# A change to a kernel

A Trainium2 kernel in raw Bass for eight cores. Each change is traced through the code before it is run; then its result is given, and at the end why.

## The inputs

From the reference program:

~~~python
kernel_name = 'mk_seq_postln_d1_jaxref_2048_860b9f'
def setup_inputs(seed: int = 0):
    np.random.seed(seed)
    _w = jnp.asarray
    def _L0_attn_setup():
        import jax, jax.numpy as jnp
        import numpy as np
        D_INNER = 2048
        D_STATE = 16
        DT_RANK = 128
        BATCH = 2
        SEQLEN = 2048
        key = jax.random.key(seed)
        ks = jax.random.split(key, 5)
        x = jax.random.normal(ks[0], (BATCH, SEQLEN, D_INNER), dtype=jnp.float32)
        x_proj_w = jax.random.normal(ks[1], (DT_RANK + 2 * D_STATE, D_INNER), dtype=jnp.float32) * (1.0 / np.sqrt(D_INNER))
        dt_proj_w = jax.random.normal(ks[2], (D_INNER, DT_RANK), dtype=jnp.float32) * (1.0 / np.sqrt(DT_RANK))
        dt_proj_b = jax.random.normal(ks[3], (D_INNER,), dtype=jnp.float32) * 0.1
        a_init = jnp.broadcast_to(jnp.arange(1, D_STATE + 1, dtype=jnp.float32)[None, :], (D_INNER, D_STATE))
        A_log = jnp.log(a_init)
        D_param = jnp.ones((D_INNER,), dtype=jnp.float32)
        return {'x': x, 'x_proj_w': x_proj_w, 'dt_proj_w': dt_proj_w, 'dt_proj_b': dt_proj_b, 'A_log': A_log, 'D_param': D_param}
    _L0_attn_in = _L0_attn_setup()
    def _L0_ffn_setup():
        import jax, jax.numpy as jnp
        import numpy as np
        EPS = 1e-07
        CURVATURE = 1.0
        MAX_NORM_RATIO = 0.99
        B, L, N, K = (4, 2048, 2048, 2048)
        def _ternary_init(key, n, k):
            rand = jax.random.normal(key, (n, k), dtype=jnp.float32)
            threshold = 0.5 * jnp.mean(jnp.abs(rand))
            return jnp.where(rand > threshold, 1.0, jnp.where(rand < -threshold, -1.0, 0.0)).astype(jnp.float32)
        key = jax.random.key(seed)
        kx, kw = jax.random.split(key)
        x = jax.random.normal(kx, (B, L, N), dtype=jnp.float32)
        weight = _ternary_init(kw, N, K)
        scale = jnp.full((K,), 1.0 / np.sqrt(N), dtype=jnp.float32)
        return {'x': x, 'weight': weight, 'scale': scale}
    _L0_ffn_in = _L0_ffn_setup()
    _d = {
        "L0_attn_x": _L0_attn_in["x"],
        "L0_attn_x_proj_w": _L0_attn_in["x_proj_w"],
        "L0_attn_dt_proj_w": _L0_attn_in["dt_proj_w"],
        "L0_attn_dt_proj_b": _L0_attn_in["dt_proj_b"],
        "L0_attn_A_log": _L0_attn_in["A_log"],
        "L0_attn_D_param": _L0_attn_in["D_param"],
        "L0_ffn_weight": _L0_ffn_in["weight"],
        "L0_ffn_scale": _L0_ffn_in["scale"],
    }
    _x0 = _d["L0_attn_x"]
    _d["L0_attn_x"] = jax.random.normal(jax.random.fold_in(jax.random.key(seed), 1), (8, 2048, 2048), dtype=_x0.dtype)
    del _x0
    return _d
~~~

## The kernel

This version passes the check below. Parts that the changes do not touch are left out, as marked.

~~~python
import numpy as np
import ml_dtypes
import concourse.bass as bass
import concourse.mybir as mybir
from concourse.bass_utils import run_bass_kernel_spmd
from contextlib import ExitStack
F32 = mybir.dt.float32
BF16 = mybir.dt.bfloat16
AF = mybir.ActivationFunctionType
ALU = mybir.AluOpType
L = 2048
DM = 2048
NST = 16
TL = 512
NCH = L // TL
NDT = DM // 128
NKT = 16
NTB = TL // 128
NP = NST // 2
STEPS = NDT * NP
NK = NCH * STEPS
NJ = NCH * NDT
END = NK + STEPS
EPS_LN = 1e-5
EPS_F = 1e-7
MAXN = 0.99
RD = 1.0 / DM
SEMS = (
# ... lines 29 to 35 left out
    "a_exp", "d1_add", "d0", "a0", "carry", "zero_col", "bc_ev", "du_ev", "sp_exp", "sp_ln", "dae", "st_ev",
    "r_ev", "mhi_ev", "mean_ev", "mrow_ev", "chi_ev", "cw_ev", "e_ev", "srr", "see", "see_v",
    "arow", "fe", "sq", "lnq", "rq",
    "nmr", "o_ev", "o_ev_v",
    "a_neg", "diag_d", "diag_h", "diag", "diag_c", "scan", "row", "row_t", "r2", "r2_t",
    "cmul", "u_h", "u",
)
TP = (1, 3, 5)
GP = (0, 2, 4, 6, 7)
NTP = len(TP)
LAST = NCH - 1
S_MEAN = 10
S_MROW = 18
S_FFN = 13
S_RT = 13
S_SRR = ((48, 52, 56, 60), (52, 54, 56, 60))
S_VAR = 62
S_SEE = ((71, 74, 77, 80), (74, 76, 78, 80))
S_V2 = (82, 83)
S_R2 = ((89, 98, 107, 116), (90, 91, 92, 93))
FFN_STEP = 5
S_BC = 90
S_DU = 106
S_XQ = (20, 30, 44, 74)
S_CAST = 4
S_SUM = 14
SUM_GAP = 7
NH = 2
LAG = 7
NR = 26
NG = 5
ROWS = ("m2", "srd", "var", "ve", "epse", "v2r", "v2", "num", "a", "w1", "d",
        "f1", "o", "om", "f2", "ff")
PER_TB = ("nm0", "nm", "mm", "bq")
PER_TB_LAST = ("nm", "mm", "bq")
AROWS = ("lnve", "rs2", "lv", "v", "w", "ld", "rd", "lo", "ro")
def n_row(c, name, tb=None):
    per = PER_TB if c < LAST else PER_TB_LAST
    base = c * (len(ROWS) + NTB * len(PER_TB)) if c < LAST else 0
    if tb is None:
        return base + ROWS.index(name) + 1
    return base + len(ROWS) + tb * len(per) + per.index(name) + 1
def n_arow(c, name):
    return c * len(AROWS) + AROWS.index(name) + 1
def n_a2(c, tb):
    return c * NTB + tb + 1
def r2_step(c, tb):
    return S_R2[c == LAST][tb]
def r2_at(k, after):
    for c in range(NCH):
        for tb in range(NTB):
            if (c + 1) * STEPS + r2_step(c, tb) + after == k:
                return c, tb
    return None
def ffn_at(st):
    n = st - S_FFN
    return min(max(2 * n, 0, 4 + FFN_STEP * (n - 2)), NKT * (NDT + 1))
def kt_done(kt):
    return next(st for st in range(STEPS) if ffn_at(st) >= 17 * (kt + 1))
def tile_u(j):
    return ("u_h", j + 1) if j < 2 else ("u", j - 1)
def gth(k):
    j, p = divmod(k, NP)
    return j * len(GP) + GP.index(p) + 1
class K:
    def build(s):
# ... lines 102 to 115 left out
        s.wbf_d = dr("wbf", [NKT, 128, NDT, 128], BF16, kind="Internal").ap()
        s.bcscr_d = dr("bcscr", [NP, 2 * TL], BF16, kind="Internal").ap()
        with ExitStack() as ctx:
            def sb(name, shape, dt):
                return ctx.enter_context(nc.sbuf_tensor(name, shape, dt))
            s.c_xpw = sb("c_xpw", [128, NDT, 160], BF16)
            s.c_dtw = sb("c_dtw", [128, DM], BF16)
# ... lines 123 to 127 left out
            s.c_scl = sb("c_scl", [128, NKT], F32)
            s.eye_b = sb("eye_b", [128, 128], BF16)
            s.avg_b = sb("avg_b", [128, 128], BF16)
            s.sel_b = sb("sel_b", [128, 1], BF16)
            s.cw_scl = sb("cw_scl", [128, 1], F32)
            s.state = sb("state", [128, NDT, NST], BF16)
            s.cw = sb("cw", [128, NKT, 128], BF16)
            s.mean_b = sb("mean_b", [128, TL], BF16)
# ... lines 136 to 139 left out
            s.x_b = sb("x_b", [128, 24, TL], BF16)
# ... lines 141 to 144 left out
            s.u_b = sb("u_b", [128, 2, TL], BF16)
# ... lines 146 to 153 left out
            s.r_b = sb("r_b", [128, NR, TL], BF16)
            s.rT = sb("rT", [128, NTB, DM], BF16)
            s.w_sl = sb("w_sl", [128, 2, NDT, 128], BF16)
            s.e_k = sb("e_k", [128, 2, TL], BF16)
            s.eT = sb("eT", [128, NTB, DM], BF16)
            s.r2_b = sb("r2_b", [128, DM], F32)
# ... lines 160 to 165 left out
            pa = ctx.enter_context(nc.psum_tensor("pa", [128, 2048], F32))
            pb = ctx.enter_context(nc.psum_tensor("pb", [128, 2048], F32))
# ... lines 168 to 172 left out
            s.sem = {nm: ctx.enter_context(nc.semaphore(nm)) for nm in SEMS}
# ... lines 174 to 178 left out
            block.vector(s.vector_program)
        return nc
    def x_slot(s, j):
        return s.x_b[:, j % 24, :]
    def r2(s, c, tb):
        return s.r2_late[tb] if c == LAST else s.r2_b[:]
    def t(s, name):
        names = ("mean", "srr", "see", "r2sum", "r2sq", "lnq", "rq", "nmr",
                 "nm", "mm", "bq", "m2", "var", "ve", "epse", "lnve", "rs2",
                 "v2r", "v2", "lv", "v", "w", "num", "a", "d", "ld", "rd",
                 "f1", "o", "om", "lo", "ro", "f2", "ff", "srd", "w1",
                 "nm0")
        return s.tok[:, names.index(name), :]
    def sync_program(s, e):
        S = s.sem
# ... lines 194 to 199 left out
        s.sync_ut(e, 1)
        for p in GP:
            s.sync_crep(e, 0, p)
        for k in range(END):
            c, st = divmod(k, STEPS)
            j, p = divmod(k, NP)
            if c > 0 and st in (2, 3):
                s.load_w(e, c * NKT + st - 2)
            for kt in range(2, NKT):
                if c > 0 and st == kt_done(kt - 2):
                    s.load_w(e, c * NKT + kt)
            if k < NK and p - 1 in TP:
                s.sync_ht(e, j, TP.index(p - 1))
            if p == 3 and 2 <= j + 1 < NJ:
                s.sync_ut(e, j + 1)
            if st == S_BC + 6 and c + 1 < NCH:
                s.sync_bc(e, c + 1)
            if c + 1 < NCH and st - (STEPS - 1) in GP:
                s.sync_crep(e, c + 1, st - (STEPS - 1))
            if 1 <= c < NCH and st + 1 in GP:
                s.sync_crep(e, c, st + 1)
            for g in range(NKT):
                if k == S_SUM - 4 + SUM_GAP * g:
                    s.load_w(e, g)
            if c > 0:
                s.sync_tokens(e, c - 1, st)
            if r2_at(k, 6):
                s.sync_out(e, *r2_at(k, 6))
        e.wait_ge(S["out_st"], NCH * NTB * 16)
    def sync_tokens(s, e, c, st):
        S = s.sem
        i, off = divmod(st - S_RT, 2)
        if off == 0 and 0 <= i < NDT:
            s.sync_rt(e, c, i)
        for kt in range(NKT):
            if st == kt_done(kt):
                n = c * NKT + kt
                e.wait_ge(S["e_ev"], n + 1)
                if kt == 0 and c > 0:
                    e.wait_ge(S["sq"], c * NTB)
                e.dma_start_transpose(
                    out=s.eT[:, :, kt * 128:(kt + 1) * 128],
                    in_=s.e_k[:, n % 2, :]
                ).then_inc(S["et1" if n % 2 else "et0"], 16)
    def sync_out(s, e, c, tb):
        S = s.sem
        row = c * TL + tb * 128
        if c == LAST and tb >= 2:
            e.wait_ge(S["o_ev_v"], tb - 1)
        else:
            e.wait_ge(S["o_ev"], c * NTB + tb + 1)
        e.dma_start(out=s.out_d[row:row + 128, :], in_=s.r2(c, tb)
                    ).then_inc(S["out_st"], 16)
    def sync_ht(s, e, j, w):
        S = s.sem
        k = j * NP + TP[w]
        e.wait_ge(S["scan"], k + 1)
        if j > 0:
            e.wait_ge(S["yt_mm"], (j - 1) * NTP + w + 1)
        e.dma_start_transpose(
            out=s.hT[:, w, :, :],
            in_=s.h[:, TP[w], :, :].rearrange("p n t -> p (n t)")
        ).then_inc(S["ht%d" % w], 16)
    def sync_bc(s, e, c):
        S = s.sem
# ... lines 265 to 276 left out
    def sync_crep(s, e, c, p):
        S = s.sem
        if p == 0:
            e.wait_ge(S["bc_scr"], (c + 1) * 16)
        if c > 0:
            e.wait_ge(S["cmul"], gth(c * STEPS - NP + p))
        e.dma_start(
            out=s.C_rep[:, GP.index(p), :, :].rearrange("q n t -> q (n t)"),
            in_=s.bcscr_d[p:p + 1, :].broadcast_to([128, 2 * TL])
        ).then_inc(S["crep%d" % p], 16)
    def sync_ut(s, e, j):
        S = s.sem
        e.wait_ge(S[tile_u(j)[0]], tile_u(j)[1])
        if j >= 3:
            e.wait_ge(S["b_mm"], (j - 2) * NP)
        e.dma_start_transpose(out=s.uT[:, j % 3, :, :],
                              in_=s.u_b[:, j % 2, :]
                              ).then_inc(S["ut%d" % (j % 3)], 16)
    def sync_rt(s, e, c, i):
        S = s.sem
        e.wait_ge(S["r_ev"], c * NDT + i + 1)
        if i == 0 and c > 0:
            e.wait_ge(S["r2"], c * NTB)
        e.dma_start_transpose(
            out=s.rT[:, :, i * 128:(i + 1) * 128],
            in_=s.r_b[:, (c * NDT + i) % NR, :]).then_inc(S["rt_in"], 16)
    def load_w(s, e, g):
        S = s.sem
        if g < NKT:
            e.wait_ge(S["wc%d" % (g % 2)], (g // 2 + 1) * 16)
        if g >= 2:
            e.wait_ge(S["ffn_mm"], g - 1)
        e.dma_start(out=s.w_sl[:, g % 2, :, :], in_=s.wbf_d[g % NKT]
                    ).then_inc(S["w1" if g % 2 else "w0"], 16)
    def gpsimd_program(s, e):
        S = s.sem
        e.dma_start(out=s.c_xpw[:], in_=s.xpw_d).then_inc(S["xpw_in"], 16)
        for q in range(4):
            s.gpsimd_x(e, 0, q)
        e.dma_start(out=s.c_dtw[:], in_=s.dtw_d).then_inc(S["dtw_in"], 16)
        for p in range(NH, NP):
            s.diag_b(e, 0, p, S["diag"])
        for w in range(NTP):
            s.diag_c(e, 0, w)
        for k in range(NK + S_FFN):
            c, st = divmod(k, STEPS)
            j, p = divmod(k, NP)
            if 0 < k <= NK and (k - 1) % NP in GP:
                s.gpsimd_cmul(e, k - 1)
            if p == 4 and j + 2 < NJ:
                s.tile_u(e, j + 2, S["u"])
            if p == 6 and NDT <= j + 2 < NJ:
                s.gpsimd_carry(e, j + 2)
            for g in range(NKT):
                if k == S_CAST + SUM_GAP * g:
                    if g >= 2:
                        e.wait_ge(S["wc%d" % (g % 2)], g // 2 * 16)
                    e.dma_start(out=s.wbf_d[g], in_=s.wsw_d[g]
                                ).then_inc(S["wc%d" % (g % 2)], 16)
            for q in range(4):
                if c + 1 < NCH and st == S_XQ[q]:
                    s.gpsimd_x(e, c + 1, q)
            if c + 1 < NCH and st >= STEPS - NP:
                s.diag_b(e, c + 1, st - (STEPS - NP), S["diag"])
            if 1 <= c < NCH and st + 1 in TP:
                s.diag_c(e, c, TP.index(st + 1))
            if 1 <= c <= LAST:
                s.token_values(e, c - 1, st, S["row"])
            hit = r2_at(k, 1)
            if hit and hit[0] < LAST:
                s.gpsimd_r2(e, *hit)
    def gpsimd_x(s, e, c, q):
        S = s.sem
        if c * 4 + q >= 6:
            e.wait_ge(S["d_mm"], (c * 4 + q - 6) * 4 + 4)
        j = c * NDT + q * 4
        xin = s.xT_d.rearrange("(dt p) l -> p dt l", p=128)[
            :, q * 4:q * 4 + 4, c * TL:(c + 1) * TL]
        e.dma_start(out=s.x_b[:, j % 24:j % 24 + 4, :], in_=xin
                    ).then_inc(S["xq%d" % q], 16)
    def tile_u(s, e, j, done):
        S = s.sem
        c, dt = divmod(j, NDT)
        e.wait_ge(S["sp_ln"], j + 1)
        if dt % 4 == 0:
            e.wait_ge(S["xq%d" % (dt // 4)], (c + 1) * 16)
        if j >= 2:
            e.wait_ge(S["ut%d" % ((j - 2) % 3)], ((j - 2) // 3 + 1) * 16)
        e.tensor_tensor(s.u_b[:, j % 2, :], s.delta[:, j % 3, :],
                        s.x_slot(j), ALU.mult).then_inc(done, 1)
    def gpsimd_carry(s, e, j):
        S = s.sem
        e.wait_ge(S["a0"], j - NDT + 1)
        e.wait_ge(S["st_ev"], (j - NDT) * 2 + 2)
        if j - NDT >= 3:
            e.wait_ge(S["b_mm"], (j - 2) * NP)
        e.tensor_tensor(
            s.carry[:, j % 3, :], s.a0_f[:],
            s.state[:, j % NDT, :].rearrange("p (q n) -> p q n", n=2)[
                :, :, 1], ALU.mult).then_inc(S["carry"], 1)
    def gpsimd_cmul(s, e, k):
        S = s.sem
        c, st = divmod(k, STEPS)
        p = k % NP
        g = gth(k) - 1
        if st < NP:
            e.wait_ge(S["crep%d" % p], (c + 1) * 16)
        e.wait_ge(S["scan"], k + 1)
        if g >= NG:
            e.wait_ge(S["y_mm"], g - NG + 1)
        e.tensor_tensor(s.g[:, g % NG, :, :], s.h[:, p, :, :],
                        s.C_rep[:, GP.index(p), :, :], ALU.mult
                        ).then_inc(S["cmul"], 1)
    def diag_b(s, e, c, p, done):
        S = s.sem
        e.wait_ge(S["bct_in"], (c + 1) * 16)
        if c > 0:
            e.wait_ge(S["b_mm"], c * STEPS - NP + p + 1)
        e.tensor_tensor(
            s.diagB[:, p, :, :, :],
            s.eye_b[:].unsqueeze(1).unsqueeze(2).broadcast_to(
                [128, NTB, 2, 128]),
            s.bcT[:, :, 2 * p:2 * p + 2].unsqueeze(3).broadcast_to(
                [128, NTB, 2, 128]), ALU.mult).then_inc(done, 1)
    def diag_c(s, e, c, w):
        S = s.sem
        n = NST + 2 * TP[w]
        if c > 0:
            e.wait_ge(S["yt_mm"], (c * NDT - 1) * NTP + w + 1)
        e.tensor_tensor(
            s.diagC[:, w, :, :, :],
            s.eye_b[:].unsqueeze(1).unsqueeze(2).broadcast_to(
                [128, NTB, 2, 128]),
            s.bcT[:, :, n:n + 2].unsqueeze(3).broadcast_to(
                [128, NTB, 2, 128]), ALU.mult).then_inc(S["diag_c"], 1)
    def token_values(s, e, c, st, row):
        S = s.sem
        t = s.t
        tt, ts = e.tensor_tensor, e.tensor_scalar
        def after(name):
            e.wait_ge(row, n_row(c, name))
# ... lines 418 to 447 left out
        if st == S_V2[c == LAST] + 4:
            e.wait_ge(S["arow"], n_arow(c, "rd"))
            tt(t("f1"), t("num"), t("rd"), ALU.mult).then_inc(row, 1)
            after("f1")
            tt(t("o"), t("f1"), t("v"), ALU.mult).then_inc(row, 1)
            after("o")
            ts(t("om"), t("o"), EPS_F, None, ALU.max).then_inc(row, 1)
        if st == S_V2[c == LAST] + 6:
            e.wait_ge(S["arow"], n_arow(c, "ro"))
            ts(t("f2"), t("ro"), MAXN, 1.0, ALU.mult, ALU.min
               ).then_inc(row, 1)
            after("f2")
            tt(t("ff"), t("f1"), t("f2"), ALU.mult).then_inc(row, 1)
    def token_mean(s, e, c, tb, row):
        t = s.t
        tt = e.tensor_tensor
        col = slice(tb, tb + 1)
        e.wait_ge(row, n_row(c, "nm", tb))
        tt(t("mm")[:, col], t("nm")[:, col], t("nm")[:, col], ALU.mult
           ).then_inc(row, 1)
        e.wait_ge(row, n_row(c, "mm", tb))
        tt(t("bq")[:, col], t("epse")[:, col], t("mm")[:, col],
           ALU.subtract).then_inc(row, 1)
    def gpsimd_r2(s, e, c, tb):
        S = s.sem
        t = s.t
        row = S["row"]
        col = slice(tb, tb + 1)
        n = c * NTB + tb
        e.wait_ge(S["fe"], n + 1)
        if n > 0:
            e.wait_ge(S["out_st"], n * 16)
        e.tensor_tensor(s.r2_b[:], s.eT[:, tb, :], s.rT[:, tb, :], ALU.add
                        ).then_inc(S["r2"], 1)
        e.tensor_scalar(t("nm0")[:, col], t("r2sum")[:, col], -RD, None,
                        ALU.mult).then_inc(row, 1)
        e.wait_ge(row, n_row(c, "nm0", tb))
        e.tensor_tensor(t("nm")[:, col], t("nm0")[:, col],
                        t("mean")[:, col], ALU.subtract).then_inc(row, 1)
        s.token_mean(e, c, tb, row)
    def vector_r2(s, e, tb):
        S = s.sem
        t = s.t
        row = S["row_t"]
        col = slice(tb, tb + 1)
        if tb == 0:
            e.wait_ge(row, n_row(LAST, "ff"))
            e.wait_ge(S["out_st"], LAST * NTB * 16)
        e.scalar_tensor_tensor(
            s.r2(LAST, tb), s.eT[:, tb, :], t("ff")[:, col], s.rT[:, tb, :],
            ALU.mult, ALU.add, accum_out=t("r2sum")[:, col]
        ).then_inc(S["r2_t"], 1)
        e.wait_ge(S["r2_t"], tb + 1)
        e.tensor_scalar(t("nm")[:, col], t("r2sum")[:, col], -RD, None,
                        ALU.mult).then_inc(row, 1)
        s.token_mean(e, LAST, tb, row)
    def tensor_program(s, e):
        S = s.sem
# ... lines 506 to 513 left out
        s.dpre_mm(e, 0, s.ps_f(1))
        e.wait_ge(S["bc_ev"], 1)
        s.dpre_mm(e, 1, s.ps_m)
        e.wait_ge(S["const_in"], 80)
        e.wait_ge(S["memsets"], 8)
        e.wait_ge(S["diag_d"], NDT)
        for k in range(-1, END):
            c, st = divmod(k, STEPS)
            j, p = divmod(k, NP)
            if p == 0 and 2 <= j + 2 < NJ:
                s.tensor_dpre(e, j + 2)
            if 0 <= k + 1 < NK:
                s.tensor_b(e, k + 1)
# ... lines 527 to 529 left out
                s.tensor_y(e, k - LAG)
            if (k - LAG) % NP in TP:
                s.tensor_yt(e, k - LAG)
            if k >= 0:
                s.tensor_misc(e, k, c, st)
                s.tensor_ffn(e, k, c, st)
    def bc_mm(s, e, c, dt):
        e.matmul(s.ps_bc, s.c_xpw[:, dt, 128:160], s.x_slot(c * NDT + dt),
                 start=(dt == 0), stop=(dt == NDT - 1)
                 ).then_inc(s.sem["bc_mm"], 1)
    def du_mm(s, e, c, dt, out):
        e.matmul(out, s.c_xpw[:, dt, 0:128], s.x_slot(c * NDT + dt),
                 start=(dt == 0), stop=(dt == NDT - 1)
                 ).then_inc(s.sem["du_mm"], 1)
    def dpre_mm(s, e, j, out):
        dt = j % NDT
        e.matmul(out, s.c_dtw[:, dt * 128:(dt + 1) * 128], s.du_b[:],
                 start=True, stop=True).then_inc(s.sem["dpre_mm"], 1)
    def tensor_dpre(s, e, j):
        S = s.sem
        c, dt = divmod(j - 2, NDT)
        e.wait_ge(S["sp_exp"], j)
        if dt == 2 and c > 0:
            e.wait_ge(S["mean_ev"], c)
        if dt == 3 and c > 0:
            e.wait_ge(S["mrow_ev"], c)
# ... lines 556 to 560 left out
    def tensor_y(s, e, k):
        S = s.sem
# ... lines 563 to 565 left out
        if p == 0 and j > 0:
            e.wait_ge(S["r_ev"], j)
        g = gth(k) - 1
        e.wait_ge(S["cmul"], g + 1)
# ... lines 570 to 576 left out
    def tensor_yt(s, e, k):
        S = s.sem
# ... lines 579 to 585 left out
        for tb in range(NTB):
            for n in range(2):
                mm = e.matmul(s.ps_y[:, tb * 128:(tb + 1) * 128],
                              s.hT[:, w, n * NTB + tb, :],
                              s.diagC[:, w, tb, n, :], start=False,
                              stop=False, skip_group_check=True)
        mm.then_inc(S["yt_mm"], 1)
    def tensor_b(s, e, k):
        S = s.sem
        c = k // STEPS
        j, p = divmod(k, NP)
        if p == 0:
            e.wait_ge(S["ut%d" % (j % 3)], (j // 3 + 1) * 16)
        if j % NDT == 0:
            if c == 0 and p < NH:
# ... lines 601 to 605 left out
        for tb in range(NTB):
# ... lines 607 to 611 left out
            if tb == 0 and c > 0:
                if p == 0:
                    e.wait_ge(S["carry"], j - NDT + 1)
                e.matmul(s.ps_b[:, k % 2, 1, 0:1], s.eye_b[:],
                         s.carry[:, j % 3, p:p + 1], start=False, stop=True,
                         skip_group_check=True)
        mm.then_inc(S["b_mm"], 1)
    def tensor_misc(s, e, k, c, st):
        S = s.sem
        if 1 <= c <= NCH and S_MEAN <= st < S_MEAN + 4:
            if st == S_MEAN:
                e.wait_ge(S["sp_exp"], min(k // NP + 3, NJ))
            for dt in range((st - S_MEAN) * 4, (st - S_MEAN) * 4 + 4):
                j = (c - 1) * NDT + dt
                e.wait_ge(S["r_ev"], j + 1)
                e.matmul(s.ps_m, s.avg_b[:], s.r_b[:, j % NR, :],
                         start=(dt == 0), stop=(dt == NDT - 1)
                         ).then_inc(S["mean_mm"], 1)
        if 1 <= c <= NCH and st == S_MROW:
            e.wait_ge(S["mean_ev"], c)
            e.wait_ge(S["sp_exp"], min(k // NP + 3, NJ))
            for tb in range(NTB):
                e.matmul(s.ps_m[:, tb:tb + 1],
                         s.mean_b[:, tb * 128:(tb + 1) * 128],
                         s.sel_b[:, 0:1], start=True, stop=True,
                         skip_group_check=True).then_inc(S["mrow_mm"], 1)
        if c + 1 < NCH and S_BC <= st < S_BC + 4:
            if st == S_BC:
                e.wait_ge(S["sp_exp"], k // NP + 3)
                for q in range(4):
                    e.wait_ge(S["xq%d" % q], (c + 2) * 16)
            for dt in range((st - S_BC) * 4, (st - S_BC) * 4 + 4):
                s.bc_mm(e, c + 1, dt)
        if c + 1 < NCH and S_DU <= st < S_DU + 4:
            if st == S_DU:
                e.wait_ge(S["sp_exp"], k // NP + 3)
            for dt in range((st - S_DU) * 4, (st - S_DU) * 4 + 4):
                s.du_mm(e, c + 1, dt, s.ps_m)
    def tensor_ffn(s, e, k, c, st):
        S = s.sem
        if c == 0 and st >= S_SUM and (st - S_SUM) % SUM_GAP == 0:
            g = (st - S_SUM) // SUM_GAP
            if g < NKT:
                if g >= 2:
                    e.wait_ge(S["cw_ev"], g - 1)
                e.wait_ge(S["w1" if g % 2 else "w0"], (g // 2 + 1) * 16)
                for dt in range(NDT):
                    mm = e.matmul(s.ps_f(g)[:, 0:128], s.avg_b[:],
                                  s.w_sl[:, g % 2, dt, :], start=(dt == 0),
                                  stop=(dt == NDT - 1))
                    if dt == NDT - 1:
                        mm.then_inc(S["ffn_mm"], 1)
        if not (1 <= c <= NCH and st >= S_FFN):
            return
        for m in range(ffn_at(st), ffn_at(st + 1)):
            kt, i = divmod(m, NDT + 1)
            g = c * NKT + kt
            if i == 0:
                if g - 2 >= NKT:
                    e.wait_ge(S["e_ev"], g - 2 - NKT + 1)
                else:
                    e.wait_ge(S["cw_ev"], NKT)
                e.wait_ge(S["w1" if g % 2 else "w0"], (g // 2 + 1) * 16)
            if i < NDT:
                e.matmul(s.ps_f(g), s.w_sl[:, g % 2, i, :],
                         s.r_b[:, ((c - 1) * NDT + i) % NR, :],
                         start=(i == 0), stop=False)
                continue
            if kt == 0:
                e.wait_ge(S["mean_ev"], c)
            e.matmul(s.ps_f(g), s.cw[:, kt, :], s.mean_b[:], start=False,
                     stop=True).then_inc(S["ffn_mm"], 1)
    def scalar_program(s, e):
        S = s.sem
        act = e.activation
        e.wait_ge(S["const_in"], 80)
        act(s.c_A[:], s.c_A[:], AF.Exp).then_inc(S["a_exp"], 1)
        act(s.c_D1[:], s.c_dp[:], AF.Identity, bias=1.0
            ).then_inc(S["d1_add"], 1)
        s.scalar_bc(e, 0)
        e.wait_ge(S["du_mm"], NDT)
        act(s.du_b[:], s.ps_f(0), AF.Copy).then_inc(S["du_ev"], 1)
        s.scalar_sp_exp(e, 0, s.ps_f(1))
        s.scalar_sp_ln(e, 0)
        s.scalar_sp_exp(e, 1, s.ps_m)
        s.scalar_sp_ln(e, 1)
        e.wait_ge(S["a_neg"], 1)
        e.wait_ge(S["memsets"], 8)
        s.scalar_dae(e, 0)
        s.scalar_dae(e, 1)
        for k in range(END):
            c, st = divmod(k, STEPS)
            j, p = divmod(k, NP)
            if k + 2 < NK:
                s.scalar_dae(e, k + 2)
            if p == 1 and j + 2 < NJ:
                s.scalar_sp_exp(e, j + 2, s.ps_m)
            if p == 2 and j + 2 < NJ:
                s.scalar_sp_ln(e, j + 2)
            if p == 3 and NDT <= j + 2 < NJ:
                s.scalar_first(e, j + 2)
            if p == 1 and 1 <= j <= NJ - NDT:
                s.scalar_state(e, j - 1, 1)
            if p == 5 and j < NJ - NDT:
                s.scalar_state(e, j, 0)
            if p == LAG and 1 <= j <= NJ:
                s.scalar_r(e, j - 1)
            if st == S_BC + 4 and c + 1 < NCH:
                s.scalar_bc(e, c + 1)
            if st == S_DU + 4 and c + 1 < NCH:
                e.wait_ge(S["du_mm"], (c + 2) * NDT)
                e.wait_ge(S["dpre_mm"], (c + 1) * NDT)
                act(s.du_b[:], s.ps_m, AF.Copy).then_inc(S["du_ev"], 1)
            if c == 0 and st >= S_SUM + 2 and (st - S_SUM - 2) % SUM_GAP == 0:
                g = (st - S_SUM - 2) // SUM_GAP
                if g < NKT:
                    e.wait_ge(S["ffn_mm"], g + 1)
                    act(s.cw[:, g, :], s.ps_f(g)[:, 0:128], AF.Copy,
                        scale=s.cw_scl[:, 0:1]).then_inc(S["chi_ev"], 1)
            if c > 0:
                s.scalar_tokens(e, c - 1, st)
            s.scalar_r2(e, k)
    def scalar_bc(s, e, c):
        S = s.sem
        e.wait_ge(S["bc_mm"], (c + 1) * NDT)
        if c > 0:
            e.wait_ge(S["bct_in"], c * 16)
            e.wait_ge(S["bc_scr"], c * 16)
        e.activation(s.bc32[:], s.ps_bc, AF.Copy).then_inc(S["bc_ev"], 1)
    def scalar_sp_exp(s, e, j, src):
        S = s.sem
        e.wait_ge(S["dpre_mm"], j + 1)
        if j >= 3:
            e.wait_ge(S[tile_u(j - 3)[0]], tile_u(j - 3)[1])
            e.wait_ge(S["dae"], (j - 2) * NP)
        dt = j % NDT
        e.activation(s.delta[:, j % 3, :], src, AF.Exp, bias=s.c_dtb[:, dt:dt + 1]
                     ).then_inc(S["sp_exp"], 1)
    def scalar_sp_ln(s, e, j):
        S = s.sem
        e.wait_ge(S["sp_exp"], j + 1)
        e.activation(s.delta[:, j % 3, :], s.delta[:, j % 3, :], AF.Ln, bias=1.0
                     ).then_inc(S["sp_ln"], 1)
    def scalar_dae(s, e, k):
        S = s.sem
# ... lines 757 to 767 left out
    def scalar_first(s, e, j):
        S = s.sem
# ... lines 770 to 782 left out
    def scalar_state(s, e, j, half):
        S = s.sem
        e.wait_ge(S["scan"], j * NP + 4 * half + 4)
        q = 4 * half
        e.activation(
            s.state[:, j % NDT, 2 * q:2 * q + 8],
            s.h[:, q:q + 4, :, TL - 1:TL].rearrange("p q n t -> p (q n t)"),
            AF.Copy).then_inc(S["st_ev"], 1)
    def scalar_r(s, e, j):
        S = s.sem
        e.wait_ge(S["d_mm"], j + 1)
        if j >= NR:
            old = (j - NR) // NDT
            e.wait_ge(S["ffn_mm"], (old + 2) * NKT)
            e.wait_ge(S["rt_in"], (old + 1) * NDT * 16)
        e.activation(s.r_b[:, j % NR, :], s.ps_y, AF.Copy
                     ).then_inc(S["r_ev"], 1)
    def scalar_tokens(s, e, c, st):
        S = s.sem
        act = e.activation
        t = s.t
        def after(name):
            e.wait_ge(S["arow"], n_arow(c, name))
        def after_row(name, tb=None):
            e.wait_ge(S["row" if c < LAST else "row_t"], n_row(c, name, tb))
        if st == S_MEAN + 4:
            e.wait_ge(S["mean_mm"], (c + 1) * NDT)
            e.wait_ge(S["ffn_mm"], (c + 1) * NKT)
            act(s.mean_b[:], s.ps_m, AF.Copy).then_inc(S["mhi_ev"], 1)
        if st == S_MROW + 1:
            e.wait_ge(S["mrow_mm"], (c + 1) * NTB)
            if c > 0:
                e.wait_ge(S["row"], n_row(c - 1, "var"))
            act(t("mean"), s.ps_m[:, 0:NTB], AF.Copy
                ).then_inc(S["mrow_ev"], 1)
        for kt in range(NKT):
            if st == kt_done(kt):
                n = c * NKT + kt
                e.wait_ge(S["ffn_mm"], n + NKT + 1)
                if n >= 2:
                    e.wait_ge(S["et1" if n % 2 else "et0"], n // 2 * 16)
                act(s.e_k[:, n % 2, :], s.ps_f(n), AF.Copy,
                    scale=s.c_scl[:, kt:kt + 1]).then_inc(S["e_ev"], 1)
        for tb in range(NTB):
            col = slice(tb, tb + 1)
            n = c * NTB + tb
            if st == S_SRR[c == LAST][tb]:
                if tb == 0:
                    e.wait_ge(S["rt_in"], (c + 1) * NDT * 16)
                    if c > 0:
                        e.wait_ge(S["out_st"], c * NTB * 16)
# ... lines 834 to 836 left out
                act(s.r2_b[:], s.rT[:, tb, :], AF.Square,
                    accum_out=t("srr")[:, col]).then_inc(S["srr"], 1)
            if st == S_SEE[c == LAST][tb] and not (c == LAST and tb >= 2):
                if tb == 0:
                    e.wait_ge(S["et0"], (c + 1) * NKT // 2 * 16)
                    e.wait_ge(S["et1"], (c + 1) * NKT // 2 * 16)
                    e.wait_ge(S["srr"], (c + 1) * NTB)
                else:
                    e.wait_ge(S["see"], n)
                act(s.r2_b[:], s.eT[:, tb, :], AF.Square,
                    accum_out=t("see")[:, col]).then_inc(S["see"], 1)
        if st == S_VAR + 1:
            after_row("ve")
# ... lines 850 to 865 left out
        if st == S_V2[c == LAST] + 5:
            after_row("om")
            act(t("lo"), t("om"), AF.Ln).then_inc(S["arow"], 1)
            after("lo")
            act(t("ro"), t("lo"), AF.Exp, scale=-1.0).then_inc(S["arow"], 1)
    def scalar_r2(s, e, k):
        S = s.sem
        act = e.activation
        t = s.t
        def after_row(c, name, tb=None):
            e.wait_ge(S["row" if c < LAST else "row_t"], n_row(c, name, tb))
        hit = r2_at(k, 0)
        if hit and hit[0] < LAST:
            c, tb = hit
            after_row(c, "ff")
            act(s.eT[:, tb, :], s.eT[:, tb, :], AF.Copy,
                scale=t("ff")[:, tb:tb + 1],
                accum_out=t("r2sum")[:, tb:tb + 1]).then_inc(S["fe"], 1)
        if r2_at(k, 3):
            s.scalar_r2sq(e, *r2_at(k, 3))
        if r2_at(k, 4):
            c, tb = r2_at(k, 4)
            col = slice(tb, tb + 1)
            n = n_a2(c, tb)
            after_row(c, "bq", tb)
            e.wait_ge(S["sq"], n)
            act(t("lnq")[:, col], t("r2sq")[:, col], AF.Ln, scale=RD,
                bias=t("bq")[:, col]).then_inc(S["lnq"], 1)
            e.wait_ge(S["lnq"], n)
            act(t("rq")[:, col], t("lnq")[:, col], AF.Exp, scale=-0.5
                ).then_inc(S["rq"], 1)
            e.wait_ge(S["rq"], n)
            act(t("nmr")[:, col], t("nm")[:, col], AF.Copy,
                scale=t("rq")[:, col]).then_inc(S["nmr"], 1)
        hit = r2_at(k, 5)
        if hit and not (hit[0] == LAST and hit[1] >= 2):
            c, tb = hit
            col = slice(tb, tb + 1)
            e.wait_ge(S["nmr"], n_a2(c, tb))
            act(s.r2(c, tb), s.r2(c, tb), AF.Identity,
                scale=t("rq")[:, col], bias=t("nmr")[:, col]
                ).then_inc(S["o_ev"], 1)
    def scalar_r2sq(s, e, c, tb):
        S = s.sem
        if c < LAST:
            e.wait_ge(S["r2"], c * NTB + tb + 1)
        else:
            e.wait_ge(S["r2_t"], tb + 1)
        e.activation(s.eT[:, tb, :], s.r2(c, tb), AF.Square,
                     accum_out=s.t("r2sq")[:, tb:tb + 1]
                     ).then_inc(S["sq"], 1)
    def vector_program(s, e):
        S = s.sem
        e.memset(s.dae_x[:, :, 1, 0:1], 0.0).then_inc(S["zero_col"], 1)
        e.memset(s.avg_b[:], RD).then_inc(S["memsets"], 1)
        e.memset(s.sel_b[:], 0.0).then_inc(S["memsets"], 1)
        e.memset(s.cw_scl[:], 0.0).then_inc(S["memsets"], 1)
        e.wait_ge(S["memsets"], 3)
        for q in (0, 32):
            e.memset(s.sel_b[q:q + 1, :], 1.0).then_inc(S["memsets"], 1)
        for q in (0, 32, 64):
            e.memset(s.cw_scl[q:q + 1, :], -float(DM)
# ... lines 928 to 941 left out
        for k in range(END):
# ... lines 943 to 953 left out
            if c > 0 and st == S_MEAN + 5:
                e.wait_ge(S["mhi_ev"], c)
                e.tensor_tensor(s.mean_b[32:33, :], s.ps_m[32:33, :],
                                s.mean_b[32:33, :], ALU.subtract
                                ).then_inc(S["mean_ev"], 1)
            if c == NCH:
                s.vector_last(e, st)
    def vector_last(s, e, st):
        S = s.sem
        t = s.t
        for tb in (2, 3):
            if st == S_SEE[1][tb]:
                if tb == 2:
                    e.wait_ge(S["et0"], NCH * NKT // 2 * 16)
                    e.wait_ge(S["et1"], NCH * NKT // 2 * 16)
                else:
                    e.wait_ge(S["see_v"], 1)
                e.scalar_tensor_tensor(
                    s.junk_late, s.eT[:, tb, :], 1.0, s.eT[:, tb, :],
                    ALU.mult, ALU.mult, accum_out=t("see")[:, tb:tb + 1]
                ).then_inc(S["see_v"], 1)
        s.token_values(e, LAST, st, S["row_t"])
        hit = r2_at(NK + st, 2)
        if hit and hit[0] == LAST:
            s.vector_r2(e, hit[1])
        for tb in (2, 3):
            if st == r2_step(LAST, tb) + 5:
                col = slice(tb, tb + 1)
                e.wait_ge(S["nmr"], n_a2(LAST, tb))
                e.tensor_scalar(s.r2(LAST, tb), s.r2(LAST, tb),
                                t("rq")[:, col], t("nmr")[:, col],
                                ALU.mult, ALU.add).then_inc(S["o_ev_v"], 1)
    def vector_scan(s, e, k):
        S = s.sem
        c = k // STEPS
        j, p = divmod(k, NP)
        if p % 4 == 0 and j > 0:
            e.wait_ge(S["st_ev"], min(j - 1, NJ - NDT - 1) * 2 + p // 4 + 1)
        if k >= NP and p in TP:
            e.wait_ge(S["ht%d" % TP.index(p)], j * 16)
# ... lines 994 to 1006 left out
_NC = None
def kernel(L0_attn_x, L0_attn_x_proj_w, L0_attn_dt_proj_w, L0_attn_dt_proj_b,
# ... lines 1009 to 1029 left out
    if _NC is None:
        _NC = K().build()
# ... lines 1032 to 1043 left out
~~~

## The check

Each version is built for the chip and then run in the instruction-level simulator with its race detector on. The run must end, and the outputs must be finite and agree with the reference within bounds. A version can fail by a data race, a semaphore race, a deadlock, NaN or inf, wrong values, a read of memory that it has not written, or a refusal by the build. The simulator fills memory that was never written with NaN and refuses most reads of bytes that still belong to an earlier tile. The race detector takes semaphore waits and drains, with what follows from them, as order. Queue order serves between TensorE's matmuls and transposes, except in the row-tile case below; on another engine it does not order a compute instruction's write after an earlier compute instruction's read, whatever the distance. It also counts as data races, when nothing orders them, two engines on one PSUM bank and 32-partition quadrant, reads included; two matmuls from different row tiles of one tiling mode into one bank and quadrant; and two Pool instructions in which different Q7 cores both read or both write the same 16 partitions, the cores being counted from each operand's start partition. A wait on an engine's compute instruction covers its earlier compute instructions. Most reads of SBUF or PSUM bytes last written under another tensor's name are refused, padding included.

## Change 1, to the kernel above

~~~diff
--- before.py
+++ after.py
@@ -39,6 +39,7 @@
     "nmr", "o_ev", "o_ev_v",
     "a_neg", "diag_d", "diag_h", "diag", "diag_c", "scan", "row", "row_t", "r2", "r2_t",
     "cmul", "u_h", "u",
+    "part_mm", "part_ev", "wr0", "wr1", "wr2", "wr3", "e_ev_v", "o_ev_p",
 )
 TP = (1, 3, 5)
 GP = (0, 2, 4, 6, 7)
@@ -52,6 +53,9 @@
 S_VAR = 62
 S_SEE = ((71, 74, 77, 80), (74, 76, 78, 80))
 S_V2 = (82, 83)
+RT_LAST = (119, 119, 120, 120, 121, 121, 123, 123, 125, 125, 127, 127, 128,
+           128, 129, 136)
+S_WR = 100
 S_R2 = ((89, 98, 107, 116), (90, 91, 92, 93))
 FFN_STEP = 5
 S_BC = 90
@@ -62,6 +66,8 @@
 SUM_GAP = 7
 NH = 2
 LAG = 7
+P_FFN = 72
+P_STEP = 3
 NR = 26
 NG = 5
 ROWS = ("m2", "srd", "var", "ve", "epse", "v2r", "v2", "num", "a", "w1", "d",
@@ -92,6 +98,19 @@
     return min(max(2 * n, 0, 4 + FFN_STEP * (n - 2)), NKT * (NDT + 1))
 def kt_done(kt):
     return next(st for st in range(STEPS) if ffn_at(st) >= 17 * (kt + 1))
+def partial_tiles():
+    tiles = []
+    for kt in range(NKT):
+        st = P_FFN + sum(tiles) // P_STEP
+        tiles.append(min((st - 16) // NP + 1, NDT - 2))
+    return tiles
+PART = partial_tiles()
+def part_at(st):
+    return min(max(P_STEP * (st - P_FFN), 0), sum(PART))
+def part_done(kt):
+    return P_FFN - (-sum(PART[:kt + 1]) // P_STEP)
+def mean_last(dt):
+    return max(107 + dt, NP * dt + 17)
 def tile_u(j):
     return ("u_h", j + 1) if j < 2 else ("u", j - 1)
 def gth(k):
@@ -182,6 +201,27 @@
         return s.x_b[:, j % 24, :]
     def r2(s, c, tb):
         return s.r2_late[tb] if c == LAST else s.r2_b[:]
+    def part(s, kt):
+        if kt == 15:
+            return s.u_b[:].rearrange("p s t -> p (s t)").bitcast(F32)
+        if kt in (9, 10):
+            f = s.c_xpw[:].rearrange("p d r -> p (d r)").bitcast(F32)
+            return f[:, (kt - 9) * TL:(kt - 8) * TL]
+        if kt in (12, 13):
+            f = s.c_dtw[:].bitcast(F32)
+            return f[:, (kt - 12) * TL:(kt - 11) * TL]
+        q = s.part_x(kt)
+        return s.x_b[:, q:q + 2, :].rearrange("p s t -> p (s t)").bitcast(F32)
+    def part_x(s, kt):
+        return {0: 16, 1: 18, 2: 20, 3: 22, 4: 0, 5: 2, 6: 4, 7: 6, 8: 8,
+                11: 10, 14: 12}[kt]
+    def w_rest(s, kt):
+        if kt % 4 >= 2:
+            return s.w_sl[:, kt % 2, :, :]
+        q = 12 + 4 * (kt % 4)
+        return s.r_b[:, q:q + 4, :].rearrange("p s (d k) -> p (s d) k", k=128)
+    def e_last(s, kt):
+        return s.g[:, kt % NG, kt // NG % 2, :]
     def t(s, name):
         names = ("mean", "srr", "see", "r2sum", "r2sq", "lnq", "rq", "nmr",
                  "nm", "mm", "bq", "m2", "var", "ve", "epse", "lnve", "rs2",
@@ -203,11 +243,18 @@
         for k in range(END):
             c, st = divmod(k, STEPS)
             j, p = divmod(k, NP)
-            if c > 0 and st in (2, 3):
+            if 0 < c < NCH and st in (2, 3):
                 s.load_w(e, c * NKT + st - 2)
             for kt in range(2, NKT):
-                if c > 0 and st == kt_done(kt - 2):
+                if 0 < c < NCH and st == kt_done(kt - 2):
                     s.load_w(e, c * NKT + kt)
+            for kt in range(NKT):
+                if c == LAST and st == (part_done(kt - 2) if kt >= 2 else
+                                        kt_done(kt + NKT - 2)):
+                    s.load_w(e, NCH * NKT + kt)
+            if c == LAST and st == S_WR:
+                s.load_w_rest(e, 0)
+                s.load_w_rest(e, 1)
             if k < NK and p - 1 in TP:
                 s.sync_ht(e, j, TP.index(p - 1))
             if p == 3 and 2 <= j + 1 < NJ:
@@ -221,8 +268,19 @@
             for g in range(NKT):
                 if k == S_SUM - 4 + SUM_GAP * g:
                     s.load_w(e, g)
-            if c > 0:
+            if 0 < c < NCH:
                 s.sync_tokens(e, c - 1, st)
+            for i in range(NDT):
+                if k == LAST * STEPS + RT_LAST[i]:
+                    s.sync_rt(e, LAST, i)
+            if c == NCH and st == 0:
+                s.load_w_rest(e, 2)
+                s.load_w_rest(e, 3)
+            if c == NCH and st == S_FFN:
+                for kt in range(NKT):
+                    s.sync_et_last(e, kt)
+                    if kt + 4 < NKT:
+                        s.load_w_rest(e, kt + 4)
             if r2_at(k, 6):
                 s.sync_out(e, *r2_at(k, 6))
         e.wait_ge(S["out_st"], NCH * NTB * 16)
@@ -241,13 +299,24 @@
                     out=s.eT[:, :, kt * 128:(kt + 1) * 128],
                     in_=s.e_k[:, n % 2, :]
                 ).then_inc(S["et1" if n % 2 else "et0"], 16)
+    def sync_et_last(s, e, kt):
+        S = s.sem
+        n = LAST * NKT + kt
+        e.wait_ge(S["e_ev_v"], kt + 1)
+        if kt == 0:
+            e.wait_ge(S["sq"], LAST * NTB)
+        e.dma_start_transpose(
+            out=s.eT[:, :, kt * 128:(kt + 1) * 128], in_=s.e_last(kt)
+        ).then_inc(S["et1" if n % 2 else "et0"], 16)
     def sync_out(s, e, c, tb):
         S = s.sem
         row = c * TL + tb * 128
         if c == LAST and tb >= 2:
             e.wait_ge(S["o_ev_v"], tb - 1)
+        elif c == LAST - 1:
+            e.wait_ge(S["o_ev_p"], tb + 1)
         else:
-            e.wait_ge(S["o_ev"], c * NTB + tb + 1)
+            e.wait_ge(S["o_ev"], (c if c < LAST else c - 1) * NTB + tb + 1)
         e.dma_start(out=s.out_d[row:row + 128, :], in_=s.r2(c, tb)
                     ).then_inc(S["out_st"], 16)
     def sync_ht(s, e, j, w):
@@ -304,10 +373,29 @@
         S = s.sem
         if g < NKT:
             e.wait_ge(S["wc%d" % (g % 2)], (g // 2 + 1) * 16)
-        if g >= 2:
+        n = NDT
+        if g >= NCH * NKT:
+            n = PART[g % NKT]
+        if g >= NCH * NKT + 2:
+            e.wait_ge(S["part_mm"], g - NCH * NKT - 1)
+        elif g >= 2:
             e.wait_ge(S["ffn_mm"], g - 1)
-        e.dma_start(out=s.w_sl[:, g % 2, :, :], in_=s.wbf_d[g % NKT]
+        e.dma_start(out=s.w_sl[:, g % 2, 0:n, :],
+                    in_=s.wbf_d[g % NKT, :, 0:n, :]
                     ).then_inc(S["w1" if g % 2 else "w0"], 16)
+    def load_w_rest(s, e, kt):
+        S = s.sem
+        n = PART[kt]
+        if kt < 2:
+            e.wait_ge(S["ffn_mm"], NCH * NKT)
+            e.wait_ge(S["rt_in"], LAST * NDT * 16)
+        elif kt < 4:
+            e.wait_ge(S["part_mm"], NKT - 3 + kt)
+        else:
+            e.wait_ge(S["ffn_mm"], NCH * NKT + kt - 3)
+        e.dma_start(out=s.w_rest(kt)[:, n:NDT, :],
+                    in_=s.wbf_d[kt, :, n:NDT, :]
+                    ).then_inc(S["wr%d" % (kt % 4)], 16)
     def gpsimd_program(s, e):
         S = s.sem
         e.dma_start(out=s.c_xpw[:], in_=s.xpw_d).then_inc(S["xpw_in"], 16)
@@ -318,10 +406,10 @@
             s.diag_b(e, 0, p, S["diag"])
         for w in range(NTP):
             s.diag_c(e, 0, w)
-        for k in range(NK + S_FFN):
+        for k in range(NK):
             c, st = divmod(k, STEPS)
             j, p = divmod(k, NP)
-            if 0 < k <= NK and (k - 1) % NP in GP:
+            if k > 0 and (k - 1) % NP in GP:
                 s.gpsimd_cmul(e, k - 1)
             if p == 4 and j + 2 < NJ:
                 s.tile_u(e, j + 2, S["u"])
@@ -345,6 +433,10 @@
             hit = r2_at(k, 1)
             if hit and hit[0] < LAST:
                 s.gpsimd_r2(e, *hit)
+            hit = r2_at(k, 5)
+            if hit and hit[0] == LAST - 1:
+                s.gpsimd_norm(e, hit[1])
+        s.gpsimd_cmul(e, NK - 1)
     def gpsimd_x(s, e, c, q):
         S = s.sem
         if c * 4 + q >= 6:
@@ -485,6 +577,14 @@
         e.tensor_tensor(t("nm")[:, col], t("nm0")[:, col],
                         t("mean")[:, col], ALU.subtract).then_inc(row, 1)
         s.token_mean(e, c, tb, row)
+    def gpsimd_norm(s, e, tb):
+        S = s.sem
+        t = s.t
+        col = slice(tb, tb + 1)
+        e.wait_ge(S["nmr"], n_a2(LAST - 1, tb))
+        e.tensor_scalar(s.r2_b[:], s.r2_b[:], t("rq")[:, col],
+                        t("nmr")[:, col], ALU.mult, ALU.add
+                        ).then_inc(S["o_ev_p"], 1)
     def vector_r2(s, e, tb):
         S = s.sem
         t = s.t
@@ -517,7 +617,7 @@
         e.wait_ge(S["const_in"], 80)
         e.wait_ge(S["memsets"], 8)
         e.wait_ge(S["diag_d"], NDT)
-        for k in range(-1, END):
+        for k in range(-1, NK + LAG):
             c, st = divmod(k, STEPS)
             j, p = divmod(k, NP)
             if p == 0 and 2 <= j + 2 < NJ:
@@ -533,6 +633,10 @@
             if k >= 0:
                 s.tensor_misc(e, k, c, st)
                 s.tensor_ffn(e, k, c, st)
+            for dt in range(NDT - 1):
+                if k == LAST * STEPS + mean_last(dt):
+                    s.tensor_mean_last(e, dt)
+        s.tensor_rest(e)
     def bc_mm(s, e, c, dt):
         e.matmul(s.ps_bc, s.c_xpw[:, dt, 128:160], s.x_slot(c * NDT + dt),
                  start=(dt == 0), stop=(dt == NDT - 1)
@@ -618,23 +722,19 @@
         mm.then_inc(S["b_mm"], 1)
     def tensor_misc(s, e, k, c, st):
         S = s.sem
-        if 1 <= c <= NCH and S_MEAN <= st < S_MEAN + 4:
+        if 1 <= c < NCH and S_MEAN <= st < S_MEAN + 4:
             if st == S_MEAN:
-                e.wait_ge(S["sp_exp"], min(k // NP + 3, NJ))
+                e.wait_ge(S["sp_exp"], k // NP + 3)
             for dt in range((st - S_MEAN) * 4, (st - S_MEAN) * 4 + 4):
                 j = (c - 1) * NDT + dt
                 e.wait_ge(S["r_ev"], j + 1)
                 e.matmul(s.ps_m, s.avg_b[:], s.r_b[:, j % NR, :],
                          start=(dt == 0), stop=(dt == NDT - 1)
                          ).then_inc(S["mean_mm"], 1)
-        if 1 <= c <= NCH and st == S_MROW:
+        if 1 <= c < NCH and st == S_MROW:
             e.wait_ge(S["mean_ev"], c)
-            e.wait_ge(S["sp_exp"], min(k // NP + 3, NJ))
-            for tb in range(NTB):
-                e.matmul(s.ps_m[:, tb:tb + 1],
-                         s.mean_b[:, tb * 128:(tb + 1) * 128],
-                         s.sel_b[:, 0:1], start=True, stop=True,
-                         skip_group_check=True).then_inc(S["mrow_mm"], 1)
+            e.wait_ge(S["sp_exp"], k // NP + 3)
+            s.mrow_mm(e)
         if c + 1 < NCH and S_BC <= st < S_BC + 4:
             if st == S_BC:
                 e.wait_ge(S["sp_exp"], k // NP + 3)
@@ -661,7 +761,9 @@
                                   stop=(dt == NDT - 1))
                     if dt == NDT - 1:
                         mm.then_inc(S["ffn_mm"], 1)
-        if not (1 <= c <= NCH and st >= S_FFN):
+        if c == LAST:
+            s.tensor_part(e, st)
+        if not 1 <= c < NCH:
             return
         for m in range(ffn_at(st), ffn_at(st + 1)):
             kt, i = divmod(m, NDT + 1)
@@ -681,6 +783,67 @@
                 e.wait_ge(S["mean_ev"], c)
             e.matmul(s.ps_f(g), s.cw[:, kt, :], s.mean_b[:], start=False,
                      stop=True).then_inc(S["ffn_mm"], 1)
+    def mrow_mm(s, e):
+        for tb in range(NTB):
+            e.matmul(s.ps_m[:, tb:tb + 1],
+                     s.mean_b[:, tb * 128:(tb + 1) * 128],
+                     s.sel_b[:, 0:1], start=True, stop=True,
+                     skip_group_check=True).then_inc(s.sem["mrow_mm"], 1)
+    def tensor_part(s, e, st):
+        S = s.sem
+        for m in range(part_at(st), part_at(st + 1)):
+            kt = next(q for q in range(NKT) if m < sum(PART[:q + 1]))
+            i = m - sum(PART[:kt])
+            g = NCH * NKT + kt
+            if i == 0:
+                if kt < 2:
+                    e.wait_ge(S["e_ev"], LAST * NKT - 1 + kt)
+                else:
+                    e.wait_ge(S["part_ev"], kt - 1)
+                e.wait_ge(S["w1" if g % 2 else "w0"], (g // 2 + 1) * 16)
+            if i == PART[kt] - 1:
+                e.wait_ge(S["r_ev"], LAST * NDT + i + 1)
+            mm = e.matmul(s.ps_f(kt), s.w_sl[:, g % 2, i, :],
+                          s.r_b[:, (LAST * NDT + i) % NR, :],
+                          start=(i == 0), stop=(i == PART[kt] - 1))
+            if i == PART[kt] - 1:
+                mm.then_inc(S["part_mm"], 1)
+    def tensor_mean_last(s, e, dt):
+        S = s.sem
+        if dt == 0:
+            e.wait_ge(S["sp_exp"], NJ)
+        e.wait_ge(S["r_ev"], LAST * NDT + dt + 1)
+        e.matmul(s.ps_m, s.avg_b[:], s.r_b[:, (LAST * NDT + dt) % NR, :],
+                 start=(dt == 0), stop=(dt == NDT - 1)
+                 ).then_inc(S["mean_mm"], 1)
+    def tensor_rest(s, e):
+        S = s.sem
+        s.ffn_rest(e, 0, PART[0], NDT - 1)
+        s.tensor_mean_last(e, NDT - 1)
+        s.ffn_rest(e, 0, NDT - 1, NDT)
+        s.ffn_rest(e, 1, PART[1], NDT)
+        e.wait_ge(S["mean_ev"], NCH)
+        s.ffn_mean(e, 0)
+        s.ffn_mean(e, 1)
+        s.mrow_mm(e)
+        for kt in range(2, NKT):
+            s.ffn_rest(e, kt, PART[kt], NDT)
+            s.ffn_mean(e, kt)
+    def ffn_rest(s, e, kt, first, end):
+        S = s.sem
+        if first == PART[kt]:
+            if kt < 2:
+                e.wait_ge(S["part_ev"], NKT - 1 + kt)
+            else:
+                e.wait_ge(S["e_ev_v"], kt - 1)
+            e.wait_ge(S["wr%d" % (kt % 4)], (kt // 4 + 1) * 16)
+        for dt in range(first, end):
+            e.matmul(s.ps_f(kt), s.w_rest(kt)[:, dt, :],
+                     s.r_b[:, (LAST * NDT + dt) % NR, :],
+                     start=(dt == PART[kt]), stop=False)
+    def ffn_mean(s, e, kt):
+        e.matmul(s.ps_f(kt), s.cw[:, kt, :], s.mean_b[:], start=False,
+                 stop=True).then_inc(s.sem["ffn_mm"], 1)
     def scalar_program(s, e):
         S = s.sem
         act = e.activation
@@ -728,6 +891,9 @@
                     e.wait_ge(S["ffn_mm"], g + 1)
                     act(s.cw[:, g, :], s.ps_f(g)[:, 0:128], AF.Copy,
                         scale=s.cw_scl[:, 0:1]).then_inc(S["chi_ev"], 1)
+            for kt in range(NKT):
+                if c == LAST and st == part_done(kt):
+                    s.scalar_part(e, kt)
             if c > 0:
                 s.scalar_tokens(e, c - 1, st)
             s.scalar_r2(e, k)
@@ -797,6 +963,23 @@
             e.wait_ge(S["rt_in"], (old + 1) * NDT * 16)
         e.activation(s.r_b[:, j % NR, :], s.ps_y, AF.Copy
                      ).then_inc(S["r_ev"], 1)
+    def scalar_part(s, e, kt):
+        S = s.sem
+        e.wait_ge(S["part_mm"], kt + 1)
+        if kt < 4:
+            e.wait_ge(S["d_mm"], LAST * NDT)
+        elif kt in (9, 10):
+            e.wait_ge(S["du_mm"], NCH * NDT)
+            e.wait_ge(S["bc_mm"], NCH * NDT)
+        elif kt in (12, 13):
+            e.wait_ge(S["dpre_mm"], NJ)
+        elif kt == 15:
+            e.wait_ge(S["ut%d" % ((NJ - 2) % 3)], ((NJ - 2) // 3 + 1) * 16)
+            e.wait_ge(S["ut%d" % ((NJ - 1) % 3)], ((NJ - 1) // 3 + 1) * 16)
+        else:
+            e.wait_ge(S["d_mm"], LAST * NDT + s.part_x(kt) + 2)
+        e.activation(s.part(kt), s.ps_f(kt), AF.Copy,
+                     scale=s.c_scl[:, kt:kt + 1]).then_inc(S["part_ev"], 1)
     def scalar_tokens(s, e, c, st):
         S = s.sem
         act = e.activation
@@ -816,7 +999,7 @@
             act(t("mean"), s.ps_m[:, 0:NTB], AF.Copy
                 ).then_inc(S["mrow_ev"], 1)
         for kt in range(NKT):
-            if st == kt_done(kt):
+            if c < LAST and st == kt_done(kt):
                 n = c * NKT + kt
                 e.wait_ge(S["ffn_mm"], n + NKT + 1)
                 if n >= 2:
@@ -898,7 +1081,7 @@
             act(t("nmr")[:, col], t("nm")[:, col], AF.Copy,
                 scale=t("rq")[:, col]).then_inc(S["nmr"], 1)
         hit = r2_at(k, 5)
-        if hit and not (hit[0] == LAST and hit[1] >= 2):
+        if hit and hit[0] != LAST - 1 and not (hit[0] == LAST and hit[1] >= 2):
             c, tb = hit
             col = slice(tb, tb + 1)
             e.wait_ge(S["nmr"], n_a2(c, tb))
@@ -961,6 +1144,17 @@
     def vector_last(s, e, st):
         S = s.sem
         t = s.t
+        if st == S_FFN + 6:
+            for kt in range(NKT):
+                e.wait_ge(S["ffn_mm"], NCH * NKT + kt + 1)
+                e.wait_ge(S["part_ev"], kt + 1)
+                if kt >= 2 * NG:
+                    old = LAST * NKT + kt - 2 * NG
+                    e.wait_ge(S["et1" if old % 2 else "et0"],
+                              (old // 2 + 1) * 16)
+                e.scalar_tensor_tensor(
+                    s.e_last(kt), s.ps_f(kt), s.c_scl[:, kt:kt + 1],
+                    s.part(kt), ALU.mult, ALU.add).then_inc(S["e_ev_v"], 1)
         for tb in (2, 3):
             if st == S_SEE[1][tb]:
                 if tb == 2:
~~~

### Trace

1. Hunks in order.
 - New semaphores `part_mm`, `part_ev`, `wr0..3`, `e_ev_v`, `o_ev_p`; constants `RT_LAST`, `S_WR`, `P_FFN=72`, `P_STEP=3`.
 - Helpers `partial_tiles`, `part_at`, `part_done`, `mean_last`.
 - Views: `part` (over x_b, c_xpw, c_dtw, u_b as F32), `w_rest` (r_b slots 12 to 19 or w_sl), `e_last` (g).
 - Sync: the last chunk's weight loads, `load_w_rest`, rT transposes at `RT_LAST`, `sync_et_last`, and `o_ev_p` for chunk 2's output.
 - Pool: the loop now ends at NK, `gpsimd_norm` is added, and the final cmul follows the loop.
 - TensorE: the loop ends at NK+LAG; `tensor_part` runs in chunk 3, plus `tensor_mean_last` and `tensor_rest`.
 - ScalarE: `scalar_part` evacuates partial sums; `e_k` evacuation and chunk 2's norm are removed for their cases.
 - VectorE: an evacuation of `ps_f(kt)` into g in `vector_last`.

2. Constants. `NP = NST // 2` = 8 and `STEPS = NDT * NP` = 128, so `c, st = divmod(k, STEPS)` gives st 0 to 127. NK = 512, and END = 640.

3. PART by hand, from `st = P_FFN + sum(tiles) // P_STEP` and `min((st - 16) // NP + 1, NDT - 2)`.
 - kt 0 to 2: st 72, 74, 77 give 8, 8, 8 (sum 24).
 - kt 3 to 5: st 80, 83, 86 give 9, 9, 9 (sum 51).
 - kt 6 to 8: st 89, 92, 95 give 10, 10, 10 (sum 81).
 - kt 9, 10: st 99, 102 give 11, 11 (sum 103).
 - kt 11, 12: st 106, 110 give 12, 12 (sum 127).
 - kt 13, 14: st 114, 118 give 13, 13 (sum 153).
 - kt 15: st 123 gives 14 (sum 167).

4. Semaphores into `tensor_part`. kt=0 waits `e_ev` 47: ps_f(0) was last read for n=46, so 47 is the exact count. kt=1 waits 48, the total of chunks 0 to 2. `w0` wants (64//2+1)*16 = 528, and `load_w(64)` is its 33rd increment. `load_w(66)` waits `part_mm` 1, the reader of w_sl slot 0. Ordered.

5. Does TensorE finish all the partial sums? At st=127, `part_at(128)` = min(168, 167) = 167, so m=166 runs, with i=13 of kt=15. It waits `r_ev` 48+14 = 62, posted by ScalarE at st 119. `part_mm` therefore reaches 16.

6. Buffers under `part`. Slots 16 to 23 of x_b last hold j=40 to 47, and kt 0 to 3 wait `d_mm` 48. kt=4 writes slots 0 and 1 (j=48, 49) after `d_mm` 50. kt=14 writes slots 12 and 13 after `d_mm` 62. c_xpw has 1280 F32 columns and 1024 are used, after `du_mm` and `bc_mm` 64. c_dtw has 1024 F32 columns, used after `dpre_mm` 64. u_b waits the transposes of j=62 and 63. The waits name the last TensorE or DMA readers. The d_mm increment sits in unprinted lines, so its exact place is not judged.

7. Does ScalarE perform all sixteen evacuations? The only caller is `if c == LAST and st == part_done(kt): s.scalar_part(e, kt)`. `part_done(kt)` is `P_FFN - (-sum(PART[:kt + 1]) // P_STEP)`; unary minus binds first, so it is 72 + ceil(sum/3).
 - First trips: sum 8 gives 75, sum 16 gives 78, sum 24 gives 80.
 - Middle: kt=8, sum 81, gives 99; kt=9, sum 92, gives 103.
 - Late: kt=13, sum 140, gives 119; kt=14, sum 153, gives 123.
 - Last: kt=15, sum 167; (-167)//3 = -56, giving 128.
 In chunk 3, st never equals 128. At k=512 the split is c=4, st=0, and `c == LAST` is false. `scalar_part(e, 15)` is never emitted.

8. Can another line supply the sixteenth `part_ev`? The name is new in this diff, and its sole increment is `.then_inc(S["part_ev"], 1)` in `scalar_part`, 1 per call. Fifteen calls leave it at 15. The left-out lines predate the name, so none of them can post it.

9. Who needs 16? `ffn_rest` has `if kt < 2: e.wait_ge(S["part_ev"], NKT - 1 + kt)`. kt=0 waits 15 and is satisfied. `tensor_mean_last(15)` waits `r_ev` 64, which ScalarE posts at k=519. Then `s.ffn_rest(e, 1, PART[1], NDT)` has first == PART[1] = 8 and waits 16. TensorE stops there for good.

10. Consequences. `ffn_mean(e, 0)` follows that wait, so `ffn_mm` stays 64, and VectorE stops at `e.wait_ge(S["ffn_mm"], NCH * NKT + 1)`. `mrow_mm` stays 12, and ScalarE stops at its wait for 16 at st 19. Sync waits on `e_ev_v` 1. Even without TensorE's wait, VectorE's `part_ev` 16 at kt=15 would be unmet.

11. Is anything earlier at fault?
 - `load_w_rest(0)` and `(1)` write r_b slots 14, 15, 18 and 19. The last chunk uses j%26 = 22 to 25 and 0 to 11, and chunk 2's readers are covered by `ffn_mm` 64 and `rt_in` 768.
 - `sync_rt(LAST, 0)` at st 119 waits `r2` 12, posted by Pool at st 117.
 - `gpsimd_norm` waits `nmr`, which follows `sq`, so the ScalarE read of r2_b is complete. Its last call is at st 121, inside the shortened Pool loop; sync_out follows on `o_ev_p`, and for the last chunk's first rows `o_ev` wants 9 and 10 after 8 earlier ones.
 - `tensor_mean_last(0)` at st 107 waits `sp_exp` 64, posted at st 105, so ps_m is no longer being read.

12. Operand legality. ScalarE reads F32 PSUM and writes F32 SBUF views. VectorE's new `scalar_tensor_tensor` has one PSUM tensor input and one in SBUF, within the Trainium skill's PSUM page rule of at most one tensor input from PSUM. Each `bitcast(F32)` view starts on a multiple of 4 bytes. Nothing here points to a refusal.

13. Weighing. The missing sixteenth evacuation occurs on every schedule: part_done(15) is 128, one past the last st, and TensorE waits for a count that cannot come. No certain race or bad read precedes it in the printed lines. The forecast is a hang at `part_ev` >= 16 in `ffn_rest` for kt=1.

Verdict before the run: it deadlocks (chance of passing: 3 in 100).

### Result

The version deadlocked.

~~~text
DeadlockException: Deadlock detected!
simulate(): machine quiescent with 5 timeline(s) still parked — deadlock:
  Core 0: PE is stuck at I-12975 (EventSemaphore, just before kernel.py:841): part_ev (Sem183) is 15 and must be >= 16. Everything found on this core that adds to it has run; ACT I-16279 (Activation, kernel.py:981) is the last in program order.
  Core 0: SP is stuck at I-1325 (EventSemaphore, just before kernel.py:308): e_ev_v (Sem188) is 0 and must be >= 1. DVE I-18624 (TensorScalarPtr, kernel.py:1155) would add 1, but comes 2 instructions after I-18622, where DVE is stuck; 15 more instructions would add to it.
  Core 0: DVE is stuck at I-18622 (EventSemaphore, just before kernel.py:1155): ffn_mm (Sem138) is 64 and must be >= 65. PE I-12986 (Matmult, kernel.py:845) would add 1, but comes 11 instructions after I-12975, where PE is stuck; 15 more instructions would add to it.
  Core 0: ACT is stuck at I-16297 (EventSemaphore, just before kernel.py:999): mrow_mm (Sem137) is 12 and must be >= 16. PE I-12988 (Matmult, kernel.py:788) would add 1, but comes 13 instructions after I-12975, where PE is stuck; 3 more instructions would add to it.
  Core 0: PL is stuck at I-18761 (EventSemaphore, just after kernel.py:479): barrier_Pool_Activation_PE_DVE_SP_gather (Sem96) is 0 and must be >= 4. ACT I-18752 (Drain, just after kernel.py:1081) would add 1, but comes 78 instructions after I-16297, where ACT is stuck; 3 more instructions would add to it.
~~~

## Trying a fix

Steps 7 to 9 found it: PE's `part_ev` stays at 15 of 16 because `part_done(15)` is 128. Comparing absolute `k` emits that evacuation at 512. Separately, `et0`/`et1` now have overlapping transposes under VectorE's partial waits; the patch also makes SP wait for the previous same-parity one.

~~~diff
--- before.py
+++ after.py
@@ -306,4 +306,6 @@
         if kt == 0:
             e.wait_ge(S["sq"], LAST * NTB)
+        if kt >= 2:
+            e.wait_ge(S["et1" if n % 2 else "et0"], n // 2 * 16)
         e.dma_start_transpose(
             out=s.eT[:, :, kt * 128:(kt + 1) * 128], in_=s.e_last(kt)
@@ -893,5 +895,5 @@
                         scale=s.cw_scl[:, 0:1]).then_inc(S["chi_ev"], 1)
             for kt in range(NKT):
-                if c == LAST and st == part_done(kt):
+                if k == LAST * STEPS + part_done(kt):
                     s.scalar_part(e, kt)
             if c > 0:
~~~

At k=512 ScalarE waits `part_mm` 16, which TensorE posts from k=511 without needing `part_ev`, so the sixteenth count arrives. For n=50, SP waits `et0` 400, exactly the count through n=48, so later increments follow those that VectorE counts. The added waits form no cycle. The main risk is a race in the tail that the deadlock hid, perhaps through the left-out views `r2_late` and `junk_late`. Chance of passing: 80 in 100.

The patched version passed the check.

The run confirms that the patched ScalarE line cures the deadlock; the patched version was not run on a chip. The added SP wait was not tested alone, so the run does not prove its need. It gives up overlap of same-parity transposes. The forecast's "without needing `part_ev`" is true only of the matmuls at k=511: tile 15's first matmul, at k=507, waits for `part_ev` 14, which the fourteenth evacuation posts, so the sixteenth is not needed.

## Why change 1 failed

A wait at a count needs emitted increments that add up to it, and a step compared with a loop remainder emits nothing past the remainder's range. The rule follows from the code, and the message bears it out. Before the change the evacuations hung on `kt_done`, whose last value is 69, well inside a chunk's 128 steps. A chip would hang too (not run): the Trainium skill's page on debugging hangs lists unsatisfiable semaphore waits as a cause.

The trace in hindsight. The forecast was right. Step 7 decided it, by running `part_done` to kt=15; step 8 fixed the count, and step 9 named the wait that the message reports. Step 10's stopped counts match the message as well. These deciding steps hold.

Step 6 partly rested on unprinted `d_mm` lines and said so. The deadlock itself does not settle the buffer reuse in steps 6 and 11; the patched version keeps those lines and met no objection in the simulator.

The trace did not weigh VectorE's waits on `et0` and `et1` while several transposes may be in flight on each; the deadlock came before any of them.

To carry over. When work is scheduled by a computed step compared with a loop remainder, evaluate the largest step of any item against the remainder's largest value, here 128 against 127. Then add up the emitted increments and compare the sum with the highest wait.
